# A change to a kernel

A Trainium2 kernel in raw Bass. Each change is traced through the code before it is run; then its result is given, and at the end why.

## The inputs

The reference program's inputs, by name, type and shape:

~~~text
x: float32 [2500, 256]
src: int32 [40000]
dst: int32 [40000]
edge_attr_256: float32 [40000, 256]
L0_gnn_W_l_f: float32 [128, 256]
L0_gnn_b_l_f: float32 [128]
L0_gnn_W_r_f: float32 [128, 256]
L0_gnn_W_l_b: float32 [128, 256]
L0_gnn_b_l_b: float32 [128]
L0_gnn_W_r_b: float32 [128, 256]
L0_gnn_gamma: float32 [256]
L0_gnn_beta: float32 [256]
L0_mix_wq: float32 [256, 256]
L0_mix_wk: float32 [256, 256]
L0_mix_wv: float32 [256, 256]
L0_mix_wo: float32 [256, 256]
L0_mix_bo: float32 [256]
L0_mix_ln_k_g: float32 [64]
L0_mix_ln_k_b: float32 [64]
L0_mix_ln_v_g: float32 [64]
L0_mix_ln_v_b: float32 [64]
L0_ffn_router_w: float32 [8, 256]
L0_ffn_w1: float32 [8, 256, 256]
L0_ffn_b1: float32 [8, 256]
L0_ffn_w2: float32 [8, 256, 256]
L0_ffn_b2: float32 [8, 256]
L1_gnn_W1: float32 [256, 256]
L1_gnn_b1: float32 [256]
L1_gnn_W2: float32 [256, 256]
L1_gnn_b2: float32 [256]
L1_mix_Wqkv: float32 [256, 768]
L1_mix_Wout: float32 [256, 256]
L1_mix_gamma: float32 [256]
L1_ffn_W1: float32 [256, 1024]
L1_ffn_b1: float32 [1024]
L1_ffn_Wg: float32 [1024, 8]
L1_ffn_bg: float32 [8]
L1_ffn_Wd: float32 [8, 1024, 256]
L1_ffn_bd: float32 [8, 256]
~~~

## The kernel

This version passes the check below. Parts that the changes do not touch are left out, as marked.

~~~python
import math
from contextlib import ExitStack, nullcontext
import concourse.bass as bass
from concourse import mybir
F32 = mybir.dt.float32
F16 = mybir.dt.float16
BF16 = mybir.dt.bfloat16
I32 = mybir.dt.int32
I16 = mybir.dt.int16
ALU = mybir.AluOpType
ACT = mybir.ActivationFunctionType
AX = mybir.AxisListType
NODES, DIM, EDGES = 2500, 256, 40000
P = 125
TILES = NODES // P
# ... lines 16 to 19 left out
BLOCKS, SET_BLOCKS, LANE_BLOCKS = -(-EDGES // 128), 8, 2
LANE, LANES_AT_ONCE = 32, 4
SETS = -(-BLOCKS // SET_BLOCKS)
LANES = SETS * LANES_AT_ONCE
TILE_SETS, LAST_SET = 4, 3
PART_RING = 8
PART_SLACK = PART_RING - LAST_SET - 2
ATTR_RING = 8
PAIRS, SET_PAIRS = -(-BLOCKS // 2), SET_BLOCKS // 2
EARLY = [10 + 20 * n for n in range(ATTR_RING)]
EARLY_SLOTS = 13
LATER = [k for k in range(PAIRS) if k not in EARLY]
ATTR_ORDER = EARLY + LATER
# ... lines 33 to 62 left out
class Program:
# ... lines 64 to 68 left out
    def ps(self, name, shape, dtype=F32, scope=None):
        return (scope or self.ctx).enter_context(self.nc.psum_tensor(name, shape, dtype))
# ... lines 71 to 104 left out
def layer_norm(p, c, name, x, xn, xn_T, measured_before=False):
    nc = p.nc
    with ExitStack() as scope:
# ... lines 108 to 111 left out
        turned = p.ps(f"{name}_turned", [128, 4, 512], scope=scope)
# ... lines 113 to 117 left out
        with nc.Block() as block:
# ... lines 119 to 150 left out
            def _(act):
                act.wait_ge(var_ready, 1)
                nc.scalar.activation(std[:], var[:], ACT.Sqrt).then_inc(std_ready, 1)
                for t in range(TILES):
                    act.wait_ge(transposed, t + 1)
                    nc.scalar.activation(xn_T[:, :, t * P:(t + 1) * P],
                                         turned[:, t % 4, 0:KB * P].rearrange("p (k n) -> p k n", k=KB),
                                         ACT.Copy).then_inc(copied, 1)
class EdgeKeys:
    GROUPS = WINDOWS // P
    def __init__(self, p, c, A, adj, wide, scope):
# ... lines 162 to 175 left out
        def spare(dtype, *shape):
            nonlocal taken
            size = math.prod(shape)
            part = late.bitcast(dtype)[:P, taken:taken + size]
            taken += size
            return part.rearrange("p (g n) -> p g n", g=shape[0]) if len(shape) > 1 else part
# ... lines 182 to 289 left out
def neighbour_sums(p, c, A, made_first, ek, adj, x, xn, xn_T, parts, sums, row_size, w_kv):
# ... lines 291 to 295 left out
    with ExitStack() as scope:
# ... lines 297 to 309 left out
        banks = p.ps("nm_banks", [128, 8, 512], scope=scope)
        acc, turned, total, projected = banks[:P, 0:2], banks[:P, 2:4].bitcast(F16), banks[:, 4:6], banks[:P, 6:8]
# ... lines 312 to 319 left out
        projected_ready, high_ready, low_ready = sem("projected_ready"), sem("high_ready"), sem("low_ready")
# ... lines 321 to 325 left out
        with nc.Block() as block:
# ... lines 327 to 349 left out
            def _(dve):
                def build(i):
# ... lines 352 to 354 left out
                    for hot, numbers, found in ((hot_a, order, ek.places), (hot_key, key_order, ek.keys)):
                        half_row = hot.shape[-1] // 2
                        every = [128, HOTS, half_row, 2]
                        last = nc.vector.tensor_tensor(hot[:, i % RING].rearrange("p n (m two) -> p n m two", two=2),
# ... lines 359 to 367 left out
                def keep_low(t):
                    dve.wait_ge(high_ready, t + 1)
                    split = projected[:, t % 2, 0:DIM].rearrange("p (d f) -> p d f", d=2)
                    nc.vector.tensor_tensor(parts[:, t, :, HALF + 1:], split, parts[:, t, :, 0:HALF], ALU.subtract).then_inc(low_ready, 1)
                def keep_total(n):
                    dve.wait_ge(total_ready, n + 1)
                    nc.vector.tensor_copy(sums[:, n % TILES, n // TILES, :], total[:P, n % 2, 0:HALF + 1]).then_inc(total_kept, 1)
# ... lines 375 to 468 left out
            def _(pe):
# ... lines 470 to 478 left out
                def sum_sources(t, j):
# ... lines 480 to 483 left out
                    for b in range(j * BATCHES, (j + 1) * BATCHES):
                        nc.tensor.matmul(total[:P, t % 2, 0:HALF + 1], adj_T[:, t % 2, b, :], parts[:, b, 0, 0:HALF + 1],
                                         start=(b == 0), stop=False, skip_group_check=True)
                        last = nc.tensor.matmul(total[:P, t % 2, 0:HALF], adj_T[:, t % 2, b, :], parts[:, b, 0, HALF + 1:],
# ... lines 488 to 497 left out
                def project(t):
# ... lines 499 to 501 left out
                    for k in range(KB):
                        last = nc.tensor.matmul(projected[:, t % 2, 0:DIM], xn_T[:, k, t * P:(t + 1) * P], w[:, k, :],
                                                start=(k == 0), stop=(k == KB - 1))
                    last.then_inc(projected_ready, 1)
# ... lines 506 to 514 left out
                for k in range(KB):
                    for d in range(2):
                        last = nc.tensor.transpose(total[:, 0, (k * 2 + d) * HALF:(k * 2 + d + 1) * HALF],
# ... lines 518 to 547 left out
                for b in range(TILES):
                    n = TILES + b
                    pe.wait_ge(total_kept, n - 1)
                    for t in range(TILES):
                        nc.tensor.matmul(total[:P, n % 2, 0:HALF + 1], adj[:P, t, b * P:(b + 1) * P], parts[:, t, 1, 0:HALF + 1],
                                         start=(t == 0), stop=False, skip_group_check=True)
                        last = nc.tensor.matmul(total[:P, n % 2, 0:HALF], adj[:P, t, b * P:(b + 1) * P], parts[:, t, 1, HALF + 1:],
# ... lines 555 to 557 left out
            def _(act):
                def keep_window(w_):
# ... lines 560 to 563 left out
                    nc.scalar.activation(adj_T[:, t % 2, :, j * STRIP:(j + 1) * STRIP].rearrange("p b (s d) -> p b s d", s=PER_STRIP),
                                         acc[:, w_ % 2, 0:PER_STRIP * KEYS].rearrange("p (s b d) -> p b s d", s=PER_STRIP, b=TILES),
                                         ACT.Copy).then_inc(window_kept, 1)
                def keep_turned(t, j):
                    i = t * BATCHES + j
                    act.wait_ge(turn_ready, i + 1)
                    nc.scalar.activation(adj[:P, t, j * BATCH * P:(j + 1) * BATCH * P].rearrange("p (b a) -> p b a", b=BATCH),
                                         turned[:, i % 2, 0:BATCH * 128].rearrange("p (b a) -> p b a", b=BATCH)[:, :, 0:P],
                                         ACT.Copy).then_inc(turn_kept[i % 2], 1)
# ... lines 573 to 575 left out
                def keep_rows(t):
                    act.wait_ge(transposed, t + 1)
                    nc.scalar.activation(xn_T[:, :, t * P:(t + 1) * P], norm_turned[:, t % 4, 0:KB * P].rearrange("p (k n) -> p k n", k=KB),
                                         ACT.Copy).then_inc(copied, 1)
                def keep_high(t):
                    act.wait_ge(projected_ready, t + 1)
                    nc.scalar.activation(parts[:, t, :, 0:HALF], projected[:, t % 2, 0:DIM].rearrange("p (d f) -> p d f", d=2),
                                         ACT.Copy).then_inc(high_ready, 1)
                act.wait_ge(made_first.made, 2)
                nc.scalar.activation(ident[:], c.ident[:P, :P], ACT.Copy)
                root(0, *NORMS[0])
                act.wait_ge(w_turned, 1)
                nc.scalar.activation(w[:].rearrange("p k n -> p (k n)"), total[:, 0, :], ACT.Copy).then_inc(w_kept, 1)
# ... lines 589 to 604 left out
def general_sums(p, c, A, flag, parts, sums):
    nc = p.nc
    SUB, GROUP, BATCH = 2, 2, 4
    BLOCKS, GROUPS, BATCHES = EDGE_TILES // SUB, TILES // GROUP, TILES // BATCH
    W = HALF + 1
    with ExitStack() as scope:
# ... lines 611 to 621 left out
        rows = p.ps("gs_rows", [P, CHUNKS, 512], scope=scope)
        turned = p.ps("gs_turned", [P, 2, 512], F32, scope)
        bank_in = p.ps("gs_bank_in", [P, 512], scope=scope)
# ... lines 625 to 630 left out
        with nc.Block() as block:
# ... lines 632 to 738 left out
            def _(act):
                def keep_rows(t, tt):
# ... lines 741 to 743 left out
                    nc.scalar.activation(adj[:, tt, :].rearrange("p (q n) -> p q n", q=CHUNKS), rows[:, :, 0:CHUNK],
                                         ACT.Copy).then_inc(rows_copied, 1)
                def keep_sum(t):
                    act.wait_ge(in_ready, t + 1)
                    nc.scalar.activation(row(sum_in, t), bank_in[:, 0:W], ACT.Copy).then_inc(in_copied, 1)
# ... lines 749 to 757 left out
class GraphRows:
    PIECES = 2 * CHUNKS
    EARLY = 3
# ... lines 761 to 771 left out
def linear_attention(p, c, A, x, xn_T, mixer, reloaded, lanes, w_kv, own, sums, row_size, in_degree, graph_rows):
# ... lines 773 to 776 left out
    BANKS = 4
    SIDE = DIM + 1
    with ExitStack() as scope:
# ... lines 780 to 796 left out
        banks = p.ps("la_projected", [128, BANKS, 512], scope=scope)
        projected, own_banks, turned = banks[:P], banks[:, 0:2], banks[:, 2:4]
        vk = p.ps("la_vk", [128, KB, 512], scope=scope)
        product = p.ps("la_product", [128, KB, 512], scope=scope)
        sem = lambda n: p.sem("la_" + n)
        loaded, projected_ready, kept, squared, summed = sem("loaded"), sem("projected_ready"), sem("kept"), sem("squared"), sem("summed")
# ... lines 803 to 808 left out
        rows, PIECES, EARLY = graph_rows, graph_rows.PIECES, graph_rows.EARLY
        own_bank = lambda n: product[:, 1, 0:CHUNK] if n < EARLY else own_banks[:, n % 2, 0:CHUNK]
# ... lines 811 to 816 left out
        with nc.Block() as block:
# ... lines 818 to 833 left out
            def _(pe):
                def project(t):
                    if t >= BANKS:
                        pe.wait_ge(kept, t - BANKS + 1)
                        pe.wait_ge(squared, t - BANKS + 1)
                    for k in range(KB):
                        last = nc.tensor.matmul(projected[:, t % BANKS, :], xn_T[:, k, t * P:(t + 1) * P], w_kv[:, k, :],
                                                start=(k == 0), stop=(k == KB - 1))
                    last.then_inc(projected_ready, 1)
# ... lines 843 to 852 left out
                def own_part(n):
# ... lines 854 to 856 left out
                    if n == EARLY:
                        pe.wait_ge(kept, TILES)
                        pe.wait_ge(squared, TILES)
                    if 1 <= n < EARLY:
                        pe.wait_ge(rows.own_kept, n)
                    elif n >= EARLY + 2:
# ... lines 863 to 890 left out
                own_part(EARLY)
# ... lines 892 to 894 left out
                pe.wait_ge(rows.own_kept, EARLY)
# ... lines 896 to 899 left out
                own_part(EARLY + 1)
# ... lines 901 to 906 left out
                for n in range(2, PIECES):
                    turn(n)
                    if n + EARLY < PIECES:
                        own_part(n + EARLY)
# ... lines 911 to 992 left out
            def _(act):
# ... lines 994 to 1001 left out
                for t in range(TILES):
                    act.wait_ge(projected_ready, t + 1)
                    if t >= 2:
                        act.wait_ge(summed, t - 1)
                    nc.scalar.activation(square[:, t % 2, :], projected[:, t % BANKS, :], ACT.Square).then_inc(squared, 1)
                    nc.scalar.activation(by_side(t), projected[:, t % BANKS, :].rearrange("p (n d) -> p n d", n=2), ACT.Copy).then_inc(kept, 1)
# ... lines 1008 to 1017 left out
                for b in range(KB):
                    for h in range(128 // HEAD0):
                        d = slice(h * HEAD0, (h + 1) * HEAD0)
                        last = nc.scalar.activation(heads_vk[d, b, d], heads_full[d, b, d], ACT.Copy, scale=1.0 / NODES)
                last.then_inc(heads_ready, 1)
                keep_own(EARLY)
                act.wait_ge(kv_wo_ready, 1)
                nc.scalar.activation(kv_wo[:], product[:, :, 0:DIM], ACT.Copy).then_inc(kv_wo_kept, 1)
                keep_own(EARLY + 1)
                act.wait_ge(mixer_ready, 1)
                nc.scalar.activation(mixer[:], product[:, :, 0:DIM], ACT.Copy)
                for n in range(EARLY + 2, PIECES):
# ... lines 1030 to 1041 left out
def sage_and_mix(p, c, x, xn_T, graph_rows, mixer, reloaded, lanes, weights):
    nc = p.nc
    done = p.retire()
    with ExitStack() as scope:
# ... lines 1046 to 1050 left out
        products = p.ps("sg_products", [128, 4, 512], scope=scope)
        mixed = lambda t: products[:P, t % 4, 0:DIM]
        back = p.ps("sg_back", [P, 2, 512], scope=scope)
# ... lines 1054 to 1058 left out
        PIECES = 2 * CHUNKS
# ... lines 1060 to 1136 left out
class EdgeLanes:
    def __init__(self, p, A, outer):
# ... lines 1139 to 1141 left out
        self.dst_f = p.sb("el_dst_f", [128, SETS * SET_BLOCKS], F32, outer)
        self.place = p.sb("el_place", [128, LANES, LANE_BLOCKS], F32, outer)
        self.row_node = p.sb("el_row_node", [128, SETS], F32, outer)
# ... lines 1145 to 1153 left out
    def enter(self, p, scope):
        sb = lambda name, shape, dtype=F32: p.sb("el_" + name, shape, dtype, scope)
        sem = lambda name: p.sem("el_" + name)
        self.dst = sb("dst", [128, SETS * SET_BLOCKS], I32)
# ... lines 1158 to 1161 left out
        self.set_low, self.set_high = sb("set_low", [TILES, SETS]), sb("set_high", [TILES, SETS])
        self.up_i, self.up, self.down = sb("up_i", [TILES, SETS], I32), sb("up", [TILES, SETS]), sb("down", [TILES, SETS])
# ... lines 1164 to 1188 left out
    def pool_steps(self, pool):
        nc = self.nc
        nc.gpsimd.iota(self.up_i[:], [[1, SETS]], base=1, channel_multiplier=0)
# ... lines 1192 to 1194 left out
    def vector_first(self, dve):
# ... lines 1196 to 1204 left out
        chain.tick(nc.vector.tensor_scalar(self.offset_i[:], self.offset_i[:], LANE - 1, None, ALU.bitwise_and))
# ... lines 1206 to 1208 left out
        nc.vector.tensor_scalar(self.down[:], self.up[:], -1.0, float(SETS + 1), ALU.mult, ALU.add)
        nc.vector.tensor_scalar(self.limit[:], self.limit[:], float(SETS - 1), float(1 - TILE_SETS), ALU.min, ALU.add)
        chain.tick(nc.vector.tensor_scalar(self.end[:], self.start[:], float(P - 1), None, ALU.add))
    def vector_steps(self, dve):
# ... lines 1213 to 1217 left out
        for lane in range(LANES_AT_ONCE):
            mine = slice(lane * LANE, (lane + 1) * LANE)
            nc.vector.tensor_scalar(self.row_node[mine, :].unsqueeze(2), self.lane_low[mine, :].rearrange("p (s l) -> p s l", l=LANES_AT_ONCE)[:, :, lane:lane + 1],
# ... lines 1221 to 1233 left out
        nc.vector.tensor_scalar(self.spread[:], self.spread[:], float(1 - LANE), None, ALU.add)
        chain.tick(nc.vector.tensor_scalar(self.first[:], self.first[:], -1.0, float(SETS), ALU.mult, ALU.add))
# ... lines 1236 to 1242 left out
        nc.vector.tensor_scalar(self.found[:, 2:3], self.found[:, 0:1], PART_RING - 1, None, ALU.bitwise_and)
# ... lines 1244 to 1254 left out
class Gate:
    def __init__(self, p, scope, name, top, bias=None):
# ... lines 1257 to 1260 left out
        self.peak, self.total, self.place = sb("peak", [P, TILES]), sb("total", [P, TILES]), sb("place", [P, TILES])
# ... lines 1262 to 1271 left out
    def vector_steps(self, dve, logits, ready, count):
# ... lines 1273 to 1288 left out
        then(nc.vector.tensor_reduce(self.total[:], self.prob[:], AX.X, ALU.add))
        then(nc.vector.reciprocal(self.total[:], self.total[:]))
        then(nc.vector.tensor_tensor(self.prob[:], self.prob[:], over(self.total), ALU.mult))
# ... lines 1292 to 1299 left out
class Dispatch:
    def __init__(self, p, c, scope, name, top, rows=P, before=None, number=None):
# ... lines 1302 to 1306 left out
        self.earlier = sb("earlier", [P, P])
# ... lines 1308 to 1319 left out
        self.before = p.ps(f"{name}_before", [P, top, W], scope=scope) if before is None else before
        self.number = p.ps(f"{name}_number", [P, top, W], scope=scope) if number is None else number
# ... lines 1322 to 1386 left out
class Origins:
    def __init__(self, p, scope, name, top, tiles, hot_row=None, values=None):
# ... lines 1389 to 1393 left out
        self.part_i, self.part = sb("part_i", [P, 1], I32), sb("part", [P, 1])
# ... lines 1395 to 1416 left out
    def vector_first(self, dve):
# ... lines 1418 to 1421 left out
        nc.vector.tensor_copy(self.part[:], self.part_i[:])
# ... lines 1423 to 1460 left out
    def scalar_steps(self, act):
        act.wait_ge(self.tiles_hot, 1)
        self.nc.scalar.activation(self.values[:, 0], self.hot_tile[:], ACT.Copy, scale=self.part[:]).then_inc(self.parted, 1)
# ... lines 1464 to 1471 left out
def mixture(p, c, A, state, x, xn, xn_T, first_w, first_b, edge):
# ... lines 1473 to 1478 left out
    with ExitStack() as scope:
# ... lines 1480 to 1482 left out
        banks = p.ps("mx_banks", [128, 8, 512], scope=scope)
# ... lines 1484 to 1495 left out
        router = sb("router", [128, KB, LANE])
# ... lines 1497 to 1518 left out
        turn_use = lambda r: len(EARLY) + r
        mean, var, half, std, shift = (sb(n, [P, TILES]) for n in ("mean", "var", "half", "std", "shift"))
        w2 = sb("w2", [128, EXPERTS * KB * DIM])
        w1 = sb("w1", [128, EXPERTS * KB * DIM])
        work, held = banks[:, 0:WORK], banks[:P, WORK:WORK + HELD]
        staged = lambda q: (w1[:P, q * 4 * DIM:(q + 1) * 4 * DIM] if q < 4 else w2[:P, EXPERTS * KB * DIM - 4 * DIM:]).rearrange("p (t d) -> p t d", d=DIM)
# ... lines 1525 to 1527 left out
        projected, rows_kept, last_kept = sem("projected"), sem("rows_kept"), sem("last_kept")
# ... lines 1529 to 1533 left out
        with nc.Block() as block:
            @block.sync
            def _(sp):
# ... lines 1537 to 1541 left out
                for e in range(EXPERTS):
                    mine = slice(e * KB * DIM, (e + 1) * KB * DIM)
                    sp.dma_start(w1[:, mine].rearrange("p (k n) -> p k n", k=KB), by_block(A["ffn0_w1"][e])).then_inc(w_loaded, 16)
# ... lines 1545 to 1551 left out
                for i in range(ATTR_RING):
                    load_attributes(sp, A, edge.attr, edge.attr_loaded, i)
# ... lines 1554 to 1563 left out
                for i in range(ATTR_RING, len(EARLY) + ATTR_RING):
                    sp.wait_ge(work_ready, i - ATTR_RING + 1)
                    load_attributes(sp, A, edge.attr, edge.attr_loaded, i)
# ... lines 1567 to 1593 left out
            def _(pe):
# ... lines 1595 to 1628 left out
                for first, last_chunk in ((0, 4), (4, CHUNKS)):
                    for k in range(KB):
                        for q in range(first, last_chunk):
                            lane = q % 4 * LANE
                            last = nc.tensor.matmul(banks[lane:lane + LANE, 4 + q % 4, 0:CHUNK] if q < 4 else banks[0:LANE, 3, 0:CHUNK],
# ... lines 1634 to 1661 left out
                def project_early(e):
                    if e >= WORK:
                        pe.wait_ge(work_kept, e - WORK + 1)
                    project_attributes(pe, nc, edge.attr, edge.attr_loaded, first_w, work[:, e % WORK, :], e).then_inc(work_ready, 1)
                def project_rows(r):
# ... lines 1667 to 1675 left out
                    last.then_inc(projected, 1)
# ... lines 1677 to 1682 left out
                for e in range(len(EARLY)):
# ... lines 1684 to 1690 left out
            def _(act):
                for q in range(CHUNKS):
                    act.wait_ge(routed, q + 1)
                    lane = q % 4 * LANE
                    nc.scalar.activation(logits_T[:, q * CHUNK:(q + 1) * CHUNK],
                                         banks[lane:lane + EXPERTS, 4 + q % 4, 0:CHUNK] if q < 4 else banks[0:EXPERTS, 3, 0:CHUNK],
                                         ACT.Copy).then_inc(logits_kept, 1)
# ... lines 1698 to 1702 left out
                for s in range(-W_KEPT + 1, STEPS):
                    ahead = s + W_KEPT - 1
                    if ahead < STEPS:
                        if ahead >= W_KEPT:
                            act.wait_ge(up_ready, ahead - W_KEPT + 1)
                        for i in tiles_of(ahead):
                            at = i % (2 * W_KEPT)
                            experts[at] = owner(act, i)
                            nc.scalar.activation(w1_now[:, at, :], w1[:, bass.ds(experts[at] * (KB * DIM), KB * DIM)], ACT.Copy).then_inc(w1_kept, 1)
# ... lines 1712 to 1721 left out
                def keep_early(e):
                    act.wait_ge(work_ready, e + 1)
                    nc.scalar.activation(edge.early[:, e, :], work[:, e % WORK, :], ACT.Copy).then_inc(work_kept, 1)
                def keep_turned(r):
                    act.wait_ge(work_ready, turn_use(r) + 1)
                    nc.scalar.activation(xn_T[:, :, 2 * r * P:(2 * r + 2) * P],
                                         work[:, turn_use(r) % WORK, 0:KB * 2 * P].rearrange("p (k n) -> p k n", k=KB), ACT.Copy).then_inc(work_kept, 1)
                def begin_bias(r):
                    nc.scalar.activation(held[:, r % HELD, :].rearrange("p (t d) -> p t d", d=DIM),
                                         first_b[:].unsqueeze(1).broadcast_to([P, 2, DIM]), ACT.Copy).then_inc(biased, 1)
                def keep_rows(r):
                    act.wait_ge(projected, r + 1)
                    nc.scalar.activation(staged(r // 2)[:, r % 2 * 2:r % 2 * 2 + 2, :], held[:, r % HELD, :].rearrange("p (t d) -> p t d", d=DIM),
                                         ACT.Copy).then_inc(rows_kept, 1)
# ... lines 1736 to 1738 left out
                for e in range(len(EARLY)):
# ... lines 1740 to 1756 left out
            def _(dve):
# ... lines 1758 to 1766 left out
                then(nc.vector.tensor_tensor(gate.total[:], gate.best[0][:], gate.best[1][:], ALU.add))
                then(nc.vector.tensor_scalar(gate.total[:], gate.total[:], 1e-12, None, ALU.max))
                then(nc.vector.reciprocal(gate.total[:], gate.total[:]))
                for n in range(TOP):
                    then(nc.vector.tensor_tensor(gate.best[n][:], gate.best[n][:], gate.total[:], ALU.mult))
# ... lines 1772 to 1827 left out
                for r in pairs_in(CHUNKS - 1):
                    dve.wait_ge(projected, r + 1)
# ... lines 1830 to 1832 left out
def load_attributes(sp, A, attr, attr_loaded, i):
    k = ATTR_ORDER[i]
    s, j = k // SET_PAIRS, k % SET_PAIRS
    source = A["edge_attr_sets"][s][:, j * 2 * DIM:(j + 1) * 2 * DIM] if s < SETS - 1 else A["edge_attr_tail"]
    sp.dma_start(attr[:, i % ATTR_RING, 0:2 * DIM if s < SETS - 1 else DIM], source).then_inc(attr_loaded[i % ATTR_RING], 16)
def project_attributes(pe, nc, attr, attr_loaded, w, into, i):
    pe.wait_ge(attr_loaded[i % ATTR_RING], (i // ATTR_RING + 1) * 16)
    k = ATTR_ORDER[i]
    for n in range(min(2, BLOCKS - 2 * k)):
        for f in range(KB):
            last = nc.tensor.matmul(into[:, n * DIM:(n + 1) * DIM], attr[:, i % ATTR_RING, (n * KB + f) * 128:(n * KB + f + 1) * 128],
                                    w[:, f, :], start=(f == 0), stop=(f == KB - 1))
    return last
class Attention:
# ... lines 1847 to 1850 left out
    def __init__(self, p, c, x, xn, xn_T, in_degree, w, scope):
# ... lines 1852 to 1863 left out
        self.bank = p.ps("at_bank", [128, 3, 512], scope=scope)
# ... lines 1865 to 1875 left out
    def tensor(self, pe, u):
        nc, bank, xn_T, w = self.nc, self.bank, self.xn_T, self.w
# ... lines 1878 to 1918 left out
        if 0 <= n < TILES and not second:
# ... lines 1920 to 1922 left out
            for part in range(2):
                for b in range(KB):
                    last = nc.tensor.matmul(bank[:P, 0, part * DIM:(part + 1) * DIM], xn_T[:, b, tile_of(n)],
                                            w.qkv[:, b, 2 * part * DIM:(2 * part + 1) * DIM], start=(b == 0), stop=(b == KB - 1))
# ... lines 1927 to 1953 left out
        nc, x, xn, bank, w, chain = self.nc, self.x, self.xn, self.bank, self.w, self.chain
# ... lines 1955 to 2011 left out
            s6, half, mean, var = self.stats[:].rearrange("p (t k) -> p k t", k=6), self.half, self.mean, self.var
            dve.wait_ge(self.measured, TILES)
            nc.vector.tensor_tensor(half[:], s6[:, 1, :], s6[:, 4, :], ALU.subtract)
            nc.vector.tensor_tensor(mean[:], s6[:, 1, :], s6[:, 4, :], ALU.add)
            chain.tick(nc.vector.tensor_tensor(var[:], s6[:, 2, :], s6[:, 5, :], ALU.add))
            chain.wait(dve)
            nc.vector.tensor_scalar(mean[:], mean[:], 0.5, None, ALU.mult)
            chain.tick(nc.vector.scalar_tensor_tensor(half[:], half[:], 0.25, half[:], ALU.mult, ALU.mult))
            chain.wait(dve)
            chain.tick(nc.vector.scalar_tensor_tensor(var[:], var[:], 1.0 / DIM, half[:], ALU.mult, ALU.add))
            chain.wait(dve)
            nc.vector.tensor_scalar(var[:], var[:], LN_EPS, None, ALU.add).then_inc(self.var_ready, 1)
        if u == self.JOIN and h == 0:
            dve.wait_ge(self.std_ready, 1)
            inverse_root(dve, nc, chain, self.std, self.var, self.half)
        if self.JOIN <= u < self.JOIN + TILES // 2:
            tiles = (2 * (u - self.JOIN), 2 * (u - self.JOIN) + 1)
            for t in tiles:
                if h == 0:
                    chain.wait(dve)
                    nc.vector.scalar_tensor_tensor(xn[:, t, 0:DIM], xn[:, t, 0:DIM], self.mean[:, t:t + 1], w.gamma[:],
                                                   ALU.subtract, ALU.mult).then_inc(self.gained, 1)
                else:
                    dve.wait_ge(self.gained, t + 1)
                    dve.wait_ge(self.based, 2 * TILES)
                    nc.vector.scalar_tensor_tensor(x[:, t, :], xn[:, t, 0:DIM], self.std[:, t:t + 1], x[:, t, :], ALU.mult, ALU.add)
    def scalar(self, act, u, h):
        nc, xn, bank = self.nc, self.xn, self.bank
        if 1 <= u <= self.KEYS and h == 0:
            for t in (2 * u - 2, 2 * u - 1):
                act.wait_ge(self.k_ready, t // 2 + 1)
                act.wait_ge(self.based, t + 1)
                nc.scalar.activation(xn[:, t, 0:DIM], bank[:P, t % 3, 0:DIM], ACT.Copy).then_inc(self.k_kept, 1)
        t, late = divmod(u - self.PAIRS_AT - 1, 2)
        if 1 <= t <= TILES and not late and h == 0:
            act.wait_ge(self.stepped, t + 1)
            nc.scalar.activation(self.xn_T[:, :, (t - 1) * P:t * P], bank[:, 1, 0:KB * P].rearrange("p (k n) -> p k n", k=KB),
                                 ACT.Copy).then_inc(self.q_kept, 1)
        if 0 <= t < TILES:
            if not late and h == 1:
                act.wait_ge(self.q_less, t + 1)
                if t == 0:
                    act.wait_ge(self.prepared, 1)
                if t >= 2:
                    act.wait_ge(self.stepped, t)
                nc.scalar.activation(self.v[:, t % 2, :, 0:128], bank[:P, 0, DIM:2 * DIM].rearrange("p (b d) -> p b d", b=KB),
                                     ACT.Copy).then_inc(self.v_kept, 1)
                nc.scalar.activation(self.q[:], self.q[:], ACT.Exp).then_inc(self.q_exped, 1)
            if late and h == 0:
                act.wait_ge(self.k_less, t + 1)
                nc.scalar.activation(xn[:, t, 0:DIM], xn[:, t, 0:DIM], ACT.Exp).then_inc(self.k_exped, 1)
        if u == self.SCALE + 1 and h == 0:
            act.wait_ge(self.kv_turned, 1)
            for b in range(KB):
                for i in range(128 // HEAD1):
                    d = slice(i * HEAD1, (i + 1) * HEAD1)
                    last = nc.scalar.activation(self.heads_vk[d, b, d], bank[d, 1, b * 128 + i * HEAD1:b * 128 + (i + 1) * HEAD1], ACT.Copy)
            last.then_inc(self.heads_ready, 1)
        if self.OUTS < u <= self.OUTS + TILES // 2 and h == 0:
            for t in (2 * (u - self.OUTS) - 2, 2 * (u - self.OUTS) - 1):
                act.wait_ge(self.out_ready, t // 2 + 1)
                act.wait_ge(self.stepped, TILES + 1)
                nc.scalar.activation(xn[:, t, 0:DIM], bank[:P, t % 3, 0:DIM], ACT.Copy).then_inc(self.out_kept, 1)
        if u == self.NORM and h == 1:
            act.wait_ge(self.var_ready, 1)
# ... lines 2077 to 2088 stand in the diff
        gathered = sb("gathered", [128, GATHERED, DIM])
        hidden = sb("hidden", [128, HIDDEN_RING * SET_BLOCKS, DIM])
        order_i, order = sb("order_i", [128, P], I32), sb("order", [128, P])
        hot = sb("hot", [128, 2, SET_BLOCKS, LANE])
# ... lines 2093 to 2100 stand in the diff
        hot_ready, lane_summed, lane_kept = sem("hot_ready"), sem("lane_summed"), sem("lane_kept")
        tile_hot_ready, tile_summed, tile_kept = sem("tile_hot_ready"), sem("tile_summed"), sem("tile_kept")
        slots = lambda s: slice((s % HIDDEN_RING) * SET_BLOCKS, (s % HIDDEN_RING) * SET_BLOCKS + SET_BLOCKS)
        def pair_slots(k):
            at, n = slots(k // SET_PAIRS).start + 2 * (k % SET_PAIRS), len(blocks_of(k))
            return hidden[:, at:at + n, :]
        with nc.Block() as block:
            @block.sync
# ... lines 2109 to 2115 stand in the diff
                nc.gpsimd.iota(order_i[:], [[1, P]], base=0, channel_multiplier=0).then_inc(numbered, 1)
                pool.wait_ge(edge.stored, 32 * CHUNKS)
                for n in range(BLOCKS):
                    if n >= GATHERED:
                        pool.wait_ge(pre_ready, (n - GATHERED) // 2 + 1)
                    nc.gpsimd.indirect_dma_start(
                        out=gathered[:, n % GATHERED, :], out_offset=None, in_=edge.table, in_offset=bass.IndirectOffsetOnAxis(
                            ap=lanes.which[:, n:n + 1].bitcast(mybir.dt.uint32), axis=0)).then_inc(got[n % GATHERED], 16)
            @block.tensor
            def _(pe):
                def project(k):
# ... lines 2127 to 2157 stand in the diff
                for s in range(SETS):
                    for k in pairs_of(s):
                        if k in LATER:
# ... lines 2161 to 2175 stand in the diff
                    for t in tiles_after(s):
                        first = dve.value_load(lanes.firsts[0:1, t, 0:1], min_val=0, max_val=SETS - TILE_SETS)
                        if t >= 2:
                            dve.wait_ge(tile_summed, t - 1)
                        for k in range(TILE_SETS):
                            last = nc.vector.tensor_scalar(tile_hot[:, t % 2, k, :], order[:], float(t * P),
                                                           lanes.row_node[:, bass.ds(first + k, 1)], ALU.add, ALU.is_equal)
                        last.then_inc(tile_hot_ready, 1)
                dve.wait_ge(numbered, 1)
                dve.wait_ge(edge.stored, 32 * CHUNKS)
                nc.vector.tensor_copy(order[:], order_i[:]).then_inc(ordered, 1)
                dve.wait_ge(ordered, 1)
                attention.vector_first(dve)
                for s in range(SETS):
                    if s >= 2:
                        dve.wait_ge(lane_summed, s - 1)
                    at = slice(s * LANES_AT_ONCE, (s + 1) * LANES_AT_ONCE)
                    nc.vector.tensor_tensor(hot[:, s % 2], order[:, 0:LANE].unsqueeze(1).broadcast_to([128, SET_BLOCKS, LANE]),
                                            lanes.place[:, at, :].rearrange("p l b -> p (l b)").unsqueeze(2)
                                            .broadcast_to([128, SET_BLOCKS, LANE]), ALU.is_equal).then_inc(hot_ready, 1)
                    for k in pairs_of(s):
                        if s >= HIDDEN_RING and k == pairs_of(s)[0]:
                            dve.wait_ge(lane_summed, s - HIDDEN_RING + 1)
                        if k in EARLY:
# ... lines 2200 to 2206 stand in the diff
                        width, at = len(blocks_of(k)), 2 * k % GATHERED
                        nc.vector.tensor_tensor(pair_slots(k), ahead[:, 0:width, :], gathered[:, at:at + width, :],
                                                ALU.add).then_inc(pre_ready, 1)
                        if s < SETS - 1:
                            attention.vector(dve, k // 2, k % 2)
                    if s >= 1:
                        tile_hots(s - 1)
                tile_hots(SETS - 1)
            @block.scalar
            def _(act):
# ... lines 2217 to 2240 stand in the diff
def general_messages(p, c, A, lanes, w1, table, hidden_sum):
    nc = p.nc
    with ExitStack() as scope:
        sb = lambda name, shape, dtype=F32: p.sb("gm_" + name, shape, dtype, scope)
        sem = lambda n: p.sem("gm_" + n)
        order = sb("order", [128, NODES], I16)
        attr = sb("attr", [128, SET_BLOCKS * DIM])
        which = sb("which", [128, 1], I32)
        gathered, hidden = sb("gathered", [128, DIM]), sb("hidden", [128, DIM])
        hot = sb("hot", [128, TILES, P])
        projected = p.ps("gm_projected", [128, 512], scope=scope)
        total = p.ps("gm_total", [P, 4, 512], scope=scope)
        made, loaded, copied, passed, got = sem("made"), sem("loaded"), sem("copied"), sem("passed"), sem("got")
        projected_ready, pre_ready, hidden_ready = sem("projected_ready"), sem("pre_ready"), sem("hidden_ready")
        hot_ready, summed, added = sem("hot_ready"), sem("summed"), sem("added")
        flat = lambda a: a.rearrange("p a d -> p (a d)")
        with nc.Block() as block:
            @block.sync
            def _(sp):
                with only_if(sp, lanes.wide):
                    sp.sem_inc(pre_ready, 1)
                    with sp.Fori(0, SETS - 1) as s:
                        sp.wait_ge(pre_ready, s * SET_BLOCKS + 1)
                        sp.dma_start(attr[:], A["edge_attr_sets"][bass.ds(s, 1)].rearrange("a p x -> p (a x)")).then_inc(loaded, 16)
                    sp.wait_ge(pre_ready, (SETS - 1) * SET_BLOCKS + 1)
                    sp.dma_start(attr[:, 0:DIM], A["edge_attr_tail"]).then_inc(loaded, 16)
                    sp.wait_ge(loaded, SETS * 16)
            @block.gpsimd
            def _(pool):
                def gather(n, now):
                    pool.wait_ge(pre_ready, n + 1)
                    nc.gpsimd.tensor_copy(which[:], now).then_inc(copied, 1)
                    pool.wait_ge(copied, n + 1)
                    pool.sem_inc(passed, 1)
                    nc.gpsimd.indirect_dma_start(out=gathered[:], out_offset=None, in_=table, in_offset=bass.IndirectOffsetOnAxis(
                        ap=which[:].bitcast(mybir.dt.uint32), axis=0)).then_inc(got, 16)
                with only_if(pool, lanes.wide):
                    nc.gpsimd.iota(order[:], [[1, NODES]], base=0, channel_multiplier=0)
                    nc.gpsimd.memset(hidden_sum[:], 0.0).then_inc(made, 1)
                    with pool.Fori(0, BLOCKS) as n:
                        gather(n, lanes.which[:, bass.ds(n, 1)])
                    pool.wait_ge(got, BLOCKS * 16)
            @block.tensor
            def _(pe):
                def message(n, j):
                    pe.wait_ge(pre_ready, n + 1)
                    for f in range(KB):
                        last = nc.tensor.matmul(projected[:, 0:DIM], attr[:, (j * KB + f) * 128:(j * KB + f + 1) * 128], w1[:, f, :],
                                                start=(f == 0), stop=(f == KB - 1))
                    last.then_inc(projected_ready, 1)
                    pe.wait_ge(hidden_ready, n + 1)
                    for t in range(TILES):
                        pe.wait_ge(hot_ready, n * TILES + t + 1)
                        pe.wait_ge(added, n * TILES + t + 1)
                        nc.tensor.matmul(total[:, t % 4, 0:DIM], hot[:, t, :], hidden[:], start=True, stop=True).then_inc(summed, 1)
                with only_if(pe, lanes.wide):
                    with pe.Fori(0, SETS - 1) as s:
                        pe.wait_ge(loaded, s * 16 + 16)
                        for j in range(SET_BLOCKS):
                            message(s * SET_BLOCKS + j, j)
                    pe.wait_ge(loaded, SETS * 16)
                    message(BLOCKS - 1, 0)
            @block.vector
            def _(dve):
                with only_if(dve, lanes.wide):
                    dve.wait_ge(made, 1)
                    dve.sem_inc(added, 4)
                    with dve.Fori(0, BLOCKS) as n:
                        dve.wait_ge(projected_ready, n + 1)
                        dve.wait_ge(got, n * 16 + 16)
                        dve.wait_ge(summed, n * TILES + 1)
                        nc.vector.tensor_tensor(hidden[:], projected[:, 0:DIM], gathered[:], ALU.add).then_inc(pre_ready, 1)
                        for t in range(TILES):
                            nc.vector.tensor_scalar(hot[:, t, :], order[:, t * P:(t + 1) * P], lanes.dst_f[:, bass.ds(n, 1)], None,
                                                    ALU.is_equal).then_inc(hot_ready, 1)
                        for t in range(TILES):
                            dve.wait_ge(summed, n * TILES + t + 2)
                            dve.wait_ge(added, n * TILES + t + 4)
                            nc.vector.tensor_tensor(hidden_sum[:, t, :], total[:, t % 4, 0:DIM], hidden_sum[:, t, :],
# ... lines 2320 to 2327 left out
def node_messages(p, c, x, hidden_sum, w):
    nc = p.nc
    done = p.retire()
    with ExitStack() as scope:
        sum_T = p.sb("ms_sum_T", [128, 2, KB * P], scope=scope)
        outs = p.ps("ms_outs", [P, 4, 512], scope=scope)
        turned = p.ps("ms_turned", [128, 2, 512], scope=scope)
        sum_turned, sum_copied, message_ready, added = (p.sem("ms_sum_turned"), p.sem("ms_sum_copied"), p.sem("ms_message_ready"),
                                                        p.sem("ms_added"))
        with nc.Block() as block:
# ... lines 2338 to 2341 left out
            def _(pe):
                def turn(t):
                    if t >= 2:
                        pe.wait_ge(sum_copied, t - 1)
                    for b in range(KB):
                        last = nc.tensor.transpose(turned[:, t % 2, b * P:(b + 1) * P],
                                                   hidden_sum[:, t, b * 128:(b + 1) * 128], c.ident[:P, :P])
# ... lines 2349 to 2362 left out
            def _(act):
                for t in range(TILES):
# ... lines 2365 to 2367 left out
                    nc.scalar.activation(sum_T[:, t % 2, :], turned[:, t % 2, 0:KB * P], ACT.Copy).then_inc(sum_copied, 1)
# ... lines 2369 to 2395 left out
class EdgeInputs:
    def __init__(self, p, A, scope):
        self.table = p.nc.dram_tensor("edge_table", [NODES, DIM], F32).ap()
        self.attr = p.sb("em_attr", [128, ATTR_RING, 2 * DIM], scope=scope)
        self.early = p.sb("em_early", [128, EARLY_SLOTS, 2 * DIM], scope=scope)
        self.attr_loaded = [p.sem(f"em_attr_loaded{u}", False) for u in range(ATTR_RING)]
        self.stored, self.weights = p.sem("em_stored", False), EdgeWeights(p, A, scope)
def layer1(p, c, A, x, xn, xn_T, lanes, in_degree, w1, edge):
    done = p.retire()
    w = edge.weights
    with ExitStack() as scope:
        hidden_sum = p.sb("hidden_sum", [P, TILES, DIM], scope=scope)
        with ExitStack() as edges:
            attention = Attention(p, c, x, xn, xn_T, in_degree, w, edges)
            edge_messages(p, c, A, lanes, w1, edge, hidden_sum, attention, done)
            p.reuse(done)
        general_messages(p, c, A, lanes, w1, edge.table, hidden_sum)
        node_messages(p, c, x, hidden_sum, w)
def norm_and_one_expert(p, c, A, state, x, xn, xn_T_flat, out):
# ... lines 2415 to 2419 left out
    with ExitStack() as scope:
# ... lines 2421 to 2423 left out
        banks = p.ps("oe_banks", [128, 8, 512], scope=scope)
# ... lines 2425 to 2433 left out
        w1 = sb("w1", [128, KB, HIDDEN])
        wg = sb("wg", [128, HB, LANE])
# ... lines 2436 to 2466 left out
        with nc.Block() as block:
            @block.sync
            def _(sp):
                sp.dma_start(w1[:], by_block(A["ffn1_W1"])).then_inc(w1_loaded, 16)
# ... lines 2471 to 2488 left out
            def _(pool):
                nc.gpsimd.memset(fold[:], 0.0).then_inc(folded, 1)
                for lane in range(LANES_AT_ONCE):
                    pool.wait_ge(folded, lane + 1)
                    nc.gpsimd.affine_select(out=fold[:], in_=fold[:], compare_op=ALU.not_equal, fill=1.0, base=-lane * LANE,
# ... lines 2494 to 2518 left out
            def _(pe):
# ... lines 2520 to 2526 left out
                def raise_up(q):
                    pe.wait_ge(norm_kept, 4 * (q + 1))
                    for m in range(HB):
# ... lines 2530 to 2532 left out
                        for k in range(KB):
                            last = nc.tensor.matmul(up[:, i % 2, 0:CHUNK], w1[:, k, m * 128:(m + 1) * 128],
# ... lines 2535 to 2539 left out
                def gate_lanes(q):
# ... lines 2541 to 2543 left out
                    for m in range(HB):
                        lane = m % LANES_AT_ONCE * LANE
                        last = nc.tensor.matmul(gated_bank[lane:lane + LANE, 0:CHUNK], wg[:, m, :], hidden[:, q % 2, m, :],
# ... lines 2547 to 2613 left out
            def _(act):
                def keep_norm(t):
                    act.wait_ge(norm_turned, t + 1)
                    nc.scalar.activation(xn_T[:, :, t * P:(t + 1) * P], turned[:, t % 4, 0:KB * P].rearrange("p (k n) -> p k n", k=KB),
                                         ACT.Copy).then_inc(norm_kept, 1)
# ... lines 2619 to 2630 left out
                def keep_logits(q):
# ... lines 2632 to 2634 left out
                    nc.scalar.activation(logits_T[:, q % 2, :], gated_bank[:, 0:CHUNK], ACT.Copy).then_inc(logits_kept, 1)
                def keep_hidden(t):
                    act.wait_ge(tabled[t % STAGES], t // STAGES * 32)
                    for half in range(2):
                        n = 2 * t + half
                        act.wait_ge(turn_ready, n + 1)
                        nc.scalar.activation(stage(t)[:, 2 * half:2 * half + 2, :],
                                             turned[:P, n % 4, :].rearrange("p (m d) -> p m d", m=2), ACT.Copy).then_inc(kept_by_act, 1)
# ... lines 2643 to 2657 left out
                for i in range(TILED):
# ... lines 2659 to 2661 left out
                    nc.scalar.activation(rows_T[:, i % 4, 0:512], turned[:, i % 2 * 2, :], ACT.Copy).then_inc(low_kept, 1)
# ... lines 2663 to 2769 left out
def laid_out(i):
# ... lines 2771 to 2774 left out
    attr = np.concatenate([keep(i["edge_attr_256"]), np.zeros((BLOCKS * 128 - EDGES, DIM), np.float32)])
    blocks = attr.reshape(BLOCKS, 128, KB, 128).transpose(0, 3, 2, 1).reshape(BLOCKS, 128, DIM)
    a = {
# ... lines 2778 to 2787 left out
        "edge_attr_sets": np.ascontiguousarray(blocks[:-1].reshape(SETS - 1, SET_BLOCKS, 128, DIM).transpose(0, 2, 1, 3))
        .reshape(SETS - 1, 128, -1),
# ... lines 2790 to 2818 left out
~~~

## The check

Each version is built for the chip and then run in the instruction-level simulator with its race detector on. The run must end, and the outputs must be finite and agree with the reference within bounds. A version can fail by a data race, a semaphore race, a deadlock, NaN or inf, wrong values, a read of memory that it has not written, or a refusal by the build. The simulator fills memory that was never written with NaN and refuses most reads of bytes that still belong to an earlier tile. The race detector takes semaphore waits and drains, with what follows from them, as order. Queue order serves between TensorE's matmuls and transposes, except in the row-tile case below; on another engine it does not order a compute instruction's write after an earlier compute instruction's read, whatever the distance. It also counts as data races, when nothing orders them, two engines on one PSUM bank and 32-partition quadrant, reads included; two matmuls from different row tiles of one tiling mode into one bank and quadrant; and two Pool instructions in which different Q7 cores both read or both write the same 16 partitions, the cores being counted from each operand's start partition. A wait on an engine's compute instruction covers its earlier compute instructions. Most reads of SBUF or PSUM bytes last written under another tensor's name are refused, padding included.

## Change 1, to the kernel above

~~~diff
--- before.py
+++ after.py
@@ -2077,12 +2077,13 @@
             nc.scalar.activation(self.std[:], self.var[:], ACT.Sqrt).then_inc(self.std_ready, 1)
 def edge_messages(p, c, A, lanes, w1, edge, hidden_sum, attention, done):
     nc = p.nc
-    GATHERED, HIDDEN_RING, BANKS = 12, 2, 3
+    GATHERED, HIDDEN_RING, BANKS = 12, 2, 4
     attr, attr_loaded = edge.attr, edge.attr_loaded
     pairs_of = lambda s: range(s * SET_PAIRS, min((s + 1) * SET_PAIRS, PAIRS))
     blocks_of = lambda k: range(2 * k, min(2 * k + 2, BLOCKS))
     last_set = lambda t: min(SETS - 1, 2 * t + LAST_SET)
     tiles_after = lambda s: [t for t in range(TILES) if last_set(t) == s]
+    tiles_until = lambda s: len([t for t in range(TILES) if last_set(t) <= s])
     with ExitStack() as scope:
         sb = lambda name, shape, dtype=F32: p.sb("em_" + name, shape, dtype, scope)
         sem = lambda n, recycled=True: p.sem("em_" + n, recycled)
@@ -2093,8 +2094,8 @@
         tile_hot = sb("tile_hot", [128, 2, TILE_SETS, P])
         part = sb("part", [128, PART_RING + TILE_SETS - 1, DIM])
         projected = p.ps("em_projected", [128, BANKS, 2, DIM], scope=scope)
-        lane_sum = p.ps("em_lane_sum", [128, 512], scope=scope)
-        total = p.ps("em_total", [P, 512], scope=scope)
+        set_sums = p.ps("em_set_sums", [128, 2, DIM], scope=scope)
+        lane_sum, total = set_sums[:, 0], set_sums[:P, 1]
         got = [sem(f"got{u}", False) for u in range(GATHERED)]
         numbered, ordered = sem("numbered"), sem("ordered")
         projected_ready, pre_ready, hidden_ready = sem("projected_ready"), sem("pre_ready"), sem("hidden_ready")
@@ -2109,7 +2110,7 @@
             def _(sp):
                 clear(sp, done)
                 for i in range(len(EARLY) + ATTR_RING, PAIRS):
-                    sp.wait_ge(projected_ready, i - len(EARLY) - ATTR_RING + 1)
+                    sp.wait_ge(projected_ready, LATER[i - len(EARLY) - ATTR_RING] // 2 + 1)
                     load_attributes(sp, A, attr, attr_loaded, i)
             @block.gpsimd
             def _(pool):
@@ -2127,31 +2128,34 @@
                     r = LATER.index(k)
                     if r >= BANKS:
                         pe.wait_ge(pre_ready, LATER[r - BANKS] + 1)
-                    project_attributes(pe, nc, attr, attr_loaded, w1, projected[:, r % BANKS].rearrange("p n d -> p (n d)"),
-                                       len(EARLY) + r).then_inc(projected_ready, 1)
+                    last = project_attributes(pe, nc, attr, attr_loaded, w1, projected[:, r % BANKS].rearrange("p n d -> p (n d)"), len(EARLY) + r)
+                    if k % 2 or k + 1 not in LATER:
+                        last.then_inc(projected_ready, 1)
                 def sum_lanes(s):
                     pe.wait_ge(hot_ready, s + 1)
                     pe.wait_ge(hidden_ready, pairs_of(s)[-1] + 1)
                     if s >= 1:
                         pe.wait_ge(lane_kept, s)
+                    if tiles_until(s - 2):
+                        pe.wait_ge(tile_kept, tiles_until(s - 2))
                     for b in range(LANE_BLOCKS):
                         for lane in range(LANES_AT_ONCE):
                             n = lane * LANE_BLOCKS + b
                             if s * SET_BLOCKS + n < BLOCKS:
                                 alone = s * SET_BLOCKS + n + 1 == BLOCKS
-                                last = nc.tensor.matmul(lane_sum[lane * LANE:(lane + 1) * LANE, 0:DIM], hot[:, s % 2, n, :],
+                                last = nc.tensor.matmul(lane_sum[lane * LANE:(lane + 1) * LANE, :], hot[:, s % 2, n, :],
                                                         hidden[:, slots(s).start + n, :], start=(b == 0),
                                                         stop=(b == LANE_BLOCKS - 1 or alone))
                     last.then_inc(lane_summed, 1)
-                def sum_tiles(s):
+                def sum_tiles(s, lanes_summed):
                     for t in tiles_after(s):
                         first = pe.value_load(lanes.firsts[0:1, t, 2:3], min_val=0, max_val=PART_RING - 1)
-                        pe.wait_ge(lane_kept, s + 1)
+                        pe.wait_ge(lane_kept, lanes_summed)
                         pe.wait_ge(tile_hot_ready, t + 1)
                         if t >= 1:
                             pe.wait_ge(tile_kept, t)
                         for k in range(TILE_SETS):
-                            last = nc.tensor.matmul(total[:, 0:DIM], tile_hot[:, t % 2, k, :],
+                            last = nc.tensor.matmul(total, tile_hot[:, t % 2, k, :],
                                                     part[:, bass.ds(first + k, 1), :].rearrange("p a d -> p (a d)"),
                                                     start=(k == 0), stop=(k == TILE_SETS - 1))
                         last.then_inc(tile_summed, 1)
@@ -2161,15 +2165,15 @@
                             project(k)
                         if k % SET_PAIRS == 1:
                             attention.tensor(pe, 2 * s)
+                        if s >= 2 and k == pairs_of(s)[:2][-1]:
+                            sum_tiles(s - 2, s - 1)
                     if s >= 1:
                         sum_lanes(s - 1)
-                    if s >= 2:
-                        sum_tiles(s - 2)
                     if s < SETS - 1:
                         attention.tensor(pe, 2 * s + 1)
                 sum_lanes(SETS - 1)
-                sum_tiles(SETS - 2)
-                sum_tiles(SETS - 1)
+                for s in (SETS - 2, SETS - 1):
+                    sum_tiles(s, SETS)
             @block.vector
             def _(dve):
                 def tile_hots(s):
@@ -2200,7 +2204,7 @@
                             ahead = edge.early[:, EARLY.index(k), :].rearrange("p (n d) -> p n d", d=DIM)
                         else:
                             r = LATER.index(k)
-                            dve.wait_ge(projected_ready, r + 1)
+                            dve.wait_ge(projected_ready, k // 2 + 1)
                             ahead = projected[:, r % BANKS]
                         for n in blocks_of(k):
                             dve.wait_ge(got[n % GATHERED], 16 * (n // GATHERED + 1))
@@ -2217,24 +2221,24 @@
                 def keep_lanes(s):
                     act.wait_ge(lane_summed, s + 1)
                     if s % PART_RING < TILE_SETS - 1:
-                        nc.scalar.activation(part[:, PART_RING + s % PART_RING, :], lane_sum[:, 0:DIM], ACT.Copy)
-                    nc.scalar.activation(part[:, s % PART_RING, :], lane_sum[:, 0:DIM], ACT.Copy).then_inc(lane_kept, 1)
+                        nc.scalar.activation(part[:, PART_RING + s % PART_RING, :], lane_sum, ACT.Copy)
+                    nc.scalar.activation(part[:, s % PART_RING, :], lane_sum, ACT.Copy).then_inc(lane_kept, 1)
                 def keep_tiles(s):
                     for t in tiles_after(s):
                         act.wait_ge(tile_summed, t + 1)
-                        nc.scalar.activation(hidden_sum[:, t, :], total[:, 0:DIM], ACT.Copy).then_inc(tile_kept, 1)
+                        nc.scalar.activation(hidden_sum[:, t, :], total, ACT.Copy).then_inc(tile_kept, 1)
                 for s in range(SETS):
                     for k in pairs_of(s):
                         act.wait_ge(pre_ready, k + 1)
                         nc.scalar.activation(pair_slots(k), pair_slots(k), ACT.Relu).then_inc(hidden_ready, 1)
                         if s < SETS - 1:
                             attention.scalar(act, k // 2, k % 2)
+                        if s >= 2 and k == pairs_of(s)[:3][-1]:
+                            keep_tiles(s - 2)
                         if s >= 1 and k == pairs_of(s)[0] + 3:
                             keep_lanes(s - 1)
                     if s == SETS - 1:
                         keep_lanes(s - 1)
-                    if s >= 2:
-                        keep_tiles(s - 2)
                 keep_lanes(SETS - 1)
                 keep_tiles(SETS - 2)
                 keep_tiles(SETS - 1)
~~~

### Trace

1. Hunks in order.
 - Constants: `BANKS` 3 to 4, and a new `tiles_until(s)` counting tiles whose `last_set(t) <= s`.
 - PSUM: `em_lane_sum` and `em_total` become the two halves of one tensor, `em_set_sums` [128, 2, 256].
 - SP: the wait on `projected_ready` for attribute slots is recounted.
 - PE `project`: `projected_ready` rises once per two pairs.
 - PE `sum_lanes`: a new wait on `tile_kept`, and a new output view.
 - PE `sum_tiles`: a `lanes_summed` argument, a new output view, and a call moved from the end of a set to after its second pair.
 - DVE: the wait becomes `k // 2 + 1`.
 - ACT: new views, and `keep_tiles(s - 2)` moves to after the third pair.

2. Constants. BLOCKS = 313, SETS = 40, PAIRS = 157, TILES = 20. `last_set(t)` is 3, 5, ..., 37 for t = 0..17, and 39 for t = 18 and 19. Only odd sets have tiles, and set 39 has two.

3. PSUM space. `projected` takes 4 banks of 2 KiB (2 × 256 fp32 each). `set_sums` is 2 × 256 × 4 = 2048 bytes, one bank. `at_bank` takes 3. The sum is 8 banks, which just fits. Each matmul output in `projected` and `set_sums` is 256 columns inside one bank, so the operands are legal.

4. Does every `projected_ready` count arrive? `EARLY` is 10, 30, ..., 150, all even. Odd k always increments. An even k increments only if k + 1 is not in `LATER`, which happens at k = 156 alone. Each k // 2 from 0 to 78 therefore raises the count exactly once: pair 10 is early, and 11 raises count 6. DVE at k = 20 waits for 11, which comes from `project(21)`. That projection waits on `pre_ready` for `LATER[r - 4]`: r = 20, `LATER[16]` = 17, so 18, which DVE has already passed. No cycle closes here.

5. Attribute ring on SP. Load i reuses the slot of load i - 8, which is later pair r = i - 16. The wait is `LATER[i - 16] // 2 + 1`, the count raised at or after that projection. For i = 16, `LATER[0]` = 0 and the wait is 1, raised by `project(1)`, whose attribute is loaded already as i = 9. This closes.

6. Can the moved `sum_tiles` deadlock? In set 5, at k = 21, PE calls `sum_tiles(3, 4)`. It needs `lane_kept` 4, which is `keep_lanes(3)` in ACT's set 4 after k = 19, fed by `sum_lanes(3)` at the end of PE's set 4. It also needs `tile_hot_ready` 1, from `tile_hots(3)` at the end of DVE's set 4. All of these come earlier. In the last set `pairs_of(39)[:2][-1]` is 156, so the call still happens, and so does ACT's `[:3][-1]`.

7. Accumulation bits in the shared bank. `start=(b == 0)` of a lane matmul clears bits over the whole bank on its quadrant, the `total` half included. The Trainium skill's PSUM page says that only bits are cleared, not data. On PE each `total` group has issued its last matmul before `sum_lanes` begins and the reverse, so no open group loses its bits.

8. Bank sharing between PE and ACT, one direction: PE writes `total` while ACT reads `lane_sum`. In set S, `sum_tiles(S - 2, S - 1)` waits for `lane_kept` S - 1, the copy of the latest lane sum issued, `sum_lanes(S - 2)`. The epilogue passes SETS = 40, after `sum_lanes(39)`. This direction is ordered.

9. The other direction: PE writes `lane_sum` while ACT reads `total`. The guard is `if tiles_until(s - 2): pe.wait_ge(tile_kept, tiles_until(s - 2))`, with s the argument of `sum_lanes`. In loop set S the argument is S - 1, so it covers tiles up to set S - 3. But `sum_tiles(S - 2, ...)` has already run in the same loop set, before `sum_lanes(S - 1)`. Does the guard miss that tile?

10. Set 5 by hand. PE at k = 21 writes `total` for tile 0 and raises `tile_summed` to 1. PE then does `project(22)`, `project(23)` and `sum_lanes(4)`. There `tiles_until(2)` = 0, so no wait on `tile_kept` is made at all. ACT, after the ReLU of k = 22, runs `keep_tiles(3)`: it waits for `tile_summed` 1 and reads `total`.

11. Could another wait order the two?
 - `sum_lanes(4)` waits for `hot_ready` 5 (DVE), for `hidden_ready` 20 (ACT's ReLU of pair 19, in set 4) and for `lane_kept` 4 (ACT's set 4). All precede `keep_tiles(3)` on ACT, so none covers it.
 - `project(22)` and `project(23)` wait on `pre_ready` 19 and 20, raised by DVE for set 4, and on `attr_loaded` from SP, which follows PE's own projections.
 - `attention.tensor(pe, 10)` comes before `sum_tiles`, and `attention.tensor(pe, 11)` after `sum_lanes(4)`, so their unprinted waits cannot stand between.
 - In reverse, ACT's `keep_tiles(3)` waits only on earlier PE work: `tile_summed` 1, and `pre_ready` 23, which follows `project(23)`. It does not wait for `lane_summed` 5; that is in `keep_lanes(4)`, later on ACT.

 Nothing orders the read and the write.

12. Same bank and quadrant? `lane_sum` is `set_sums[:, 0]` and covers four 32-partition quadrants. `total` is `set_sums[:P, 1]` on partitions 0 to 124, also in all four. Disjoint columns do not help: the Trainium skill's PSUM page says that two engines on one bank × quadrant collide even at disjoint columns. The accesses are also near in time, since ACT's read becomes ready after `project(23)`, directly before `sum_lanes(4)` on PE.

13. Later trips. Every odd S from 5 to 39 repeats this: at S = 39, `sum_lanes(38)` waits for `tiles_until(36)` = 17 while tile 17 is the eighteenth. Even S is safe, as `tiles_after(S - 2)` is empty. In the epilogue `sum_lanes(39)` waits for `tiles_until(37)` = 18, which is right. The guard fits only the epilogue call and the even sets.

14. Part ring. `keep_lanes(S - 1)` follows `keep_tiles(S - 2)` on ACT, which waited for `tile_summed`; PE's reads of that tile are finished. This closes.

15. Weighing. Counts, space and progress hold. The fault is the unordered pair of `sum_lanes(4)` on PE and `keep_tiles(3)` on ACT in one PSUM bank, first met in set 5 and independent of the schedule as far as semaphores go. The forecast is a data race of the bank-conflict kind.

Verdict before the run: it fails with a data race (chance of passing: 4 in 100).

### Result

The version failed with a data race.

~~~text
PsumBankConflict: PSUM bank conflict (core 0): Activation READ(em_set_sums) and the earlier PE WRITE(em_set_sums) both use PSUM bank 7, partitions 0-31, and nothing orders them: the earlier instruction is PE instruction #3614 and engine Activation is only synchronized with PE instructions through #3609.
Prior Instruction I-13424 :  PE Matmult out=[dt.float32@em_set_sums_set:[[512, 32], [1, 256]]] in=[dt.float32@em_hidden_set+256:[[4096, 128], [1, 256]], dt.float32@em_hot_set+32:[[512, 128], [1, 32]]] start_tensor_calc=False stop_tensor_calc=True tile_size=(128, 32) tile_position=(0, 0) 
Current Instruction I-17957 : ACT Activation wait:S[em_tile_summed]>=1 out=[dt.float32@hidden_sum_set:[[5120, 125], [1, 256]]] in=[dt.float32@em_set_sums_set+256:[[512, 125], [1, 256]], 0, 1, 0] func=ActivationFunctionType.Copy  update:S[em_tile_kept]++1
~~~

## Trying a fix

Steps 9 to 11 found this fault. PE #3614 is `sum_lanes(4)`'s b = 1, lane 0 matmul; Activation, synchronized through #3609, is `keep_tiles(3)` at `em_tile_summed` 1. The new `tiles_until(s - 2)` guard must become `tiles_until(s - 1)` in both lines.

~~~diff
--- before.py
+++ after.py
@@ -2137,6 +2137,6 @@
                     if s >= 1:
                         pe.wait_ge(lane_kept, s)
-                    if tiles_until(s - 2):
-                        pe.wait_ge(tile_kept, tiles_until(s - 2))
+                    if tiles_until(s - 1):
+                        pe.wait_ge(tile_kept, tiles_until(s - 1))
                     for b in range(LANE_BLOCKS):
                         for lane in range(LANES_AT_ONCE):
~~~

`sum_lanes(4)` now waits for `tile_kept` 1, so the read precedes the write. `sum_lanes(38)` and `sum_lanes(39)` both wait for 18, all tiles issued by then. The new risk is a deadlock: `keep_tiles(3)` follows `attention.scalar(act, 11, 0)`, while `attention.tensor(pe, 11)` follows `sum_lanes(4)`. The printed waits, such as `k_ready`, suggest a lag of one step, so that cycle is unlikely. The ReLU itself needs only `project(23)`, which comes earlier. Chance of passing: 87 in 100.

The patched version passed the check.

The pass confirms that the corrected count orders `keep_tiles(3)` before `sum_lanes(4)`, and that no deadlock arises in the simulator; the patched version was not run on a chip. The patch cures the fault. In each odd set from 5 to 39, `sum_lanes` now waits for the `total` copy before it, and so also for what Activation runs ahead of that copy; one bank requires an order between the two. The cycle risk was weighed partly on left-out lines. "The ReLU itself needs only `project(23)`" is false: its add also waits for the `got` gathers and follows `attention.vector(dve, 10, 1)` on DVE, whose waits are partly left out.

## Why change 1 failed

The deciding rule is in the check: two engines on one PSUM bank and quadrant need an order, whatever the columns. The PSUM page of the Trainium skill agrees: such an overlap raises `PSUM_COLLISION` and can corrupt data. Before change 1, `em_lane_sum` and `em_total` were separate 2 KiB tensors in separate banks. A run on a chip could fail in this way whenever the two accesses overlap in time (not run).

The trace in hindsight. The forecast was right, by the real cause. Steps 9 to 11 decided it.

Step 13 is false in "The guard fits only the epilogue call and the even sets": sets 1 and 3 are safe too, since `tiles_after(1)` is empty and set 1 makes no `sum_tiles` call. Step 11's "waits only on earlier PE work: `tile_summed` 1, and `pre_ready` 23" is false as an exhaustive list: `attention.scalar(act, 10, 0)` also runs before `keep_tiles(3)`, and its waits rest partly on left-out lines. The message settles that doubt, as it finds no order between the pair. The patched version's pass bears out the counts of steps 4 to 6 in the simulator.

To carry over. When two engines come to share a PSUM bank and quadrant, or a call that uses such a shared bank is moved, recount each guard with the callee's own argument, for both directions of sharing.
